# A change to a kernel

A Trainium2 kernel in raw Bass. Each change is traced through the code before it is run; then its result is given, and at the end why.

## The inputs

The reference program's inputs, by name, type and shape:

~~~text
x: float32 [3125, 64]
src: int32 [103125]
dst: int32 [103125]
edge_attr_64: float32 [103125, 64]
edge_attr_9: float32 [103125, 9]
L0_gnn_W_l: float32 [64, 64]
L0_gnn_b_l: float32 [64]
L0_gnn_W_r: float32 [64, 64]
L0_gnn_gamma: float32 [64]
L0_gnn_beta: float32 [64]
L1_gnn_W: float32 [64, 64]
L1_gnn_b: float32 [64]
L2_gnn_Wq: float32 [64, 128]
L2_gnn_Cqk: float32 [64, 9, 128]
L2_gnn_Cv: float32 [64, 9, 128]
L2_gnn_k_w1: float32 [64, 64]
L2_gnn_k_b1: float32 [64]
L2_gnn_k_w2: float32 [64, 128]
L2_gnn_k_b2: float32 [128]
L2_gnn_v_w1: float32 [64, 64]
L2_gnn_v_b1: float32 [64]
L2_gnn_v_w2: float32 [64, 128]
L2_gnn_v_b2: float32 [128]
L2_gnn_W_out: float32 [128, 64]
L2_gnn_W_self: float32 [64, 64]
L2_gnn_gamma: float32 [64]
L2_gnn_beta: float32 [64]
L3_gnn_W_msg: float32 [128, 64]
L3_gnn_b_msg: float32 [64]
L3_gnn_W_upd: float32 [128, 64]
L3_gnn_b_upd: float32 [64]
~~~

## The kernel

This version passes the check below. Parts that the changes do not touch are left out, as marked.

~~~python
from contextlib import ExitStack
import concourse.bass as bass
from concourse import mybir
F32 = mybir.dt.float32
F32R = mybir.dt.float32r
BF16 = mybir.dt.bfloat16
FP16 = mybir.dt.float16
I32 = mybir.dt.int32
ALU = mybir.AluOpType
ACT = mybir.ActivationFunctionType
AX_X = mybir.AxisListType.X
P = 128
D = 64
N = 3125
E = 103125
TG = 4
GE = TG * P
# ... lines 18 to 26 left out
KC = 5
# ... lines 28 to 30 left out
COLG = 32
# ... lines 32 to 57 left out
    def sem(self, name):
        handle = self.nc.alloc_semaphore(f"{self.name}_{name}")
        self.sems.append(handle)
        return handle
    def sb(self, name, shape, dt=F32):
        return self.ctx.enter_context(self.nc.sbuf_tensor(f"{self.name}_{name}", shape, dt))
# ... lines 64 to 73 left out
def split_rows(eng, step, pieces, rows, rest, first, last):
    eng.tensor_copy(pieces[:, :, 0:D], rows).then_inc(step, 1)
    eng.wait_ge(step, first + 1)
    eng.tensor_tensor(rest, rows, pieces[:, :, 0:D], ALU.subtract).then_inc(step, 1)
    eng.wait_ge(step, first + 2)
    eng.tensor_copy(pieces[:, :, D:2 * D], rest).then_inc(step, 1)
    eng.wait_ge(step, first + 3)
    eng.tensor_tensor(pieces[:, :, 3 * D:4 * D], rest, pieces[:, :, D:2 * D], ALU.subtract).then_inc(last, 1)
def setup(nc, dram, sb):
    with ExitStack() as ctx:
        ph = Phase(nc, ctx, "setup")
# ... lines 85 to 109 left out
        paths = {name: ph.sb(name, [P, KC - 1, HD]) for name in ("L2_Cqk", "L2_Cv")}
# ... lines 111 to 154 left out
        for rows in (slice(0, D), slice(D, P)):
# ... lines 156 to 163 left out
        for name, half in (("L2_Cqk", slice(0, D)), ("L2_Cv", slice(D, P))):
            loads.append((paths[name][:], dram[name][0:(KC - 1) * P, :].rearrange("(c p) o -> p c o", p=P)))
            loads.append((sb["L2_C_last"][half, :], dram[name][(KC - 1) * P:, :]))
# ... lines 167 to 182 left out
        def _(act):
# ... lines 184 to 190 left out
            nc.scalar.copy(sb["win_base"][0:1, :], turn_ps[0:1, 0:GK * P]).then_inc(copied, 1)
            act.wait_ge(turned, 2)
            for s in range(SLOTS):
                nc.scalar.copy(sb["lo_tab"][:, s, :], lo_ps[s][:].rearrange("p k g -> p (k g)")).then_inc(copied, 1)
            act.wait_ge(padded, 64)
        @block.gpsimd
        def _(pool):
# ... lines 198 to 209 left out
            pool.memset(sb["ident"][:], 0.0).then_inc(ident_zero, 1)
# ... lines 211 to 216 left out
            pool.affine_select(out=sb["ident"][:], in_=sb["ident"][:], compare_op=ALU.not_equal, fill=1.0,
# ... lines 218 to 227 left out
        def _(pe):
# ... lines 229 to 235 left out
            for k in range(GK):
                mm = nc.tensor.matmul(turn_ps[0:1, k * P:(k + 1) * P], win_base[:, k:k + 1], sb["ident"][:],
# ... lines 238 to 248 left out
            for s in range(SLOTS):
                for k in range(GK):
                    mm = nc.tensor.transpose(lo_ps[s][:, k, :], lo_f[:, k, s, :], sb["ident"][:])
# ... lines 252 to 254 left out
            for s in range(SLOTS):
                for k in range(GK):
                    mm = nc.tensor.transpose(key_ps[s][:, k, :], off[:, k, s, :], sb["ident"][:])
                mm.then_inc(turned, 1)
        @block.vector
        def _(dve):
# ... lines 261 to 328 left out
            dve.tensor_reduce(head[:], sb["ident"][:].rearrange("p (d h) -> p h d", h=H), AX_X, ALU.add).then_inc(headed, 1)
# ... lines 330 to 336 left out
            for k, name in enumerate(("L2_Cqk", "L2_Cv")):
# ... lines 338 to 350 left out
            for k in range(2):
                cols = slice(k * half, (k + 1) * half)
# ... lines 353 to 382 left out
def window_starts(nc, sb, group):
    last = min(group + LOADED, NG)
    return nc.values_load_multi_w_load_instructions(
        sb["win_base"][0:1, group:last], engines=[mybir.EngineType.DVE], min_val=0, max_val=(NWIN - 1) * W,
        skip_runtime_bounds_check_because="each base was clamped to the last window when it was made")[1]
def add_group(nc, dve, sums, group, bases, added, tables):
    i = group % CGR
    turns = len(tables)
    if group >= turns:
        dve.wait_ge(added, group - turns + 1)
    window = tables[group % turns][:, :, bass.ds(bases[group % LOADED], W)]
    return dve.tensor_tensor(window, window, sums[:, :, i * W:(i + 1) * W], ALU.add)
def count_and_sum(nc, dram, sb):
    with ExitStack() as ctx:
        ph = Phase(nc, ctx, "count")
# ... lines 398 to 405 left out
        bank = [ph.ps(f"bank{b}", [P, 512]) for b in range(4)]
# ... lines 407 to 434 left out
        def _(pe):
            def apply(j, hi):
                if hi == 0:
# ... lines 438 to 440 left out
                cols = sb["chunk"][j % KEPT][:, hi, :]
                nc.tensor.matmul(sums[j % 2][:, 0, 0:CCOL], sb["pieces"][:, hi, 0:2 * D], cols, start=(hi == 0),
                                 stop=(hi == HB - 1))
                mm = nc.tensor.matmul(sums[j % 2][:, 1, 0:CCOL], sb["pieces"][:, hi, 2 * D:4 * D], cols,
                                      start=(hi == 0), stop=(hi == HB - 1))
                if hi == HB - 1:
                    mm.then_inc(applied, 1)
            for g in range(NG):
# ... lines 449 to 452 left out
                for s in range(SLOTS):
                    mm = nc.tensor.matmul(bank[g % 4][:, 0:KEYS], lo_hot[g % RING][:, s, :], key_hot[g % RING][:, s, :],
# ... lines 455 to 458 left out
            for hi in range(HB):
                apply(CHUNKS - 1, hi)
        @block.scalar
        def _(act):
            def tally_of(j, hi):
                if hi == 0:
                    act.wait_ge(evacuated, CGR * (j + 1))
                n = HB * j + hi
                if n >= 4:
                    act.wait_ge(tallied, n - 3)
                nc.scalar.activation(junk[:, n % 4, :], sb["chunk"][j % KEPT][:, hi, :], ACT.Copy,
                                     accum_out=tally[:, hi, j:j + 1]).then_inc(tallied, 1)
            for g in range(NG):
# ... lines 472 to 477 left out
                nc.scalar.copy(sb["chunk"][j % KEPT][:, :, i * W:(i + 1) * W],
                               bank[g % 4][:, 0:KEYS].rearrange("p (h w) -> p h w", w=W)).then_inc(evacuated, 1)
                if j >= 1 and i < HB:
                    tally_of(j - 1, i)
            for hi in range(HB):
                tally_of(CHUNKS - 1, hi)
# ... lines 484 to 490 left out
def weighted_sum(nc, dram, sb):
    with ExitStack() as ctx:
        ph = Phase(nc, ctx, "sum1")
# ... lines 494 to 533 left out
        def _(pe):
            pe.wait_ge(pieces_done, 1)
            for j in range(CHUNKS):
# ... lines 537 to 539 left out
                for hi in range(HB):
                    cols = sb["chunk"][j % KEPT][:, hi, :]
                    nc.tensor.matmul(sums[j % 2][:, 0, 0:CCOL], sb["pieces"][:, hi, 0:2 * D], cols, start=(hi == 0),
                                     stop=(hi == HB - 1))
                    mm = nc.tensor.matmul(sums[j % 2][:, 1, 0:CCOL], sb["pieces"][:, hi, 2 * D:4 * D], cols,
                                          start=(hi == 0), stop=(hi == HB - 1))
# ... lines 546 to 561 left out
    mm = nc.tensor.matmul(ps[:, 0:whole * D], ones, t[:, a:a + whole, :].rearrange("p b d -> p (b d)"),
                          start=(k == 0), stop=False)
    if k == len(SPANS) - 1:
        mm = nc.tensor.matmul(ps[:, 0:D], ones[0:LAST, :], t[0:LAST, HB - 1, :], start=False, stop=True)
    return mm
class Norm:
    def __init__(self, nc, ph, sb):
        self.nc, self.sb = nc, sb
# ... lines 570 to 592 left out
    def batch_dve(self, h, sum_ps, sq_ps, gamma):
# ... lines 594 to 596 left out
        dve.tensor_reduce(f[:, 0, :], sum_ps[:, 0:width].rearrange("p (b d) -> p d b", d=D), AX_X, ALU.add
# ... lines 598 to 642 left out
def layer0(nc, sb):
    with ExitStack() as ctx:
        ph = Phase(nc, ctx, "layer0")
# ... lines 646 to 651 left out
        sum_ps, sq_ps = ph.ps("sum_ps", [P, 512]), ph.ps("sq_ps", [P, 512])
# ... lines 653 to 655 left out
        def _(pe):
            for k, (a, b) in enumerate(SPANS):
                for i in range(b - a):
                    cols = slice((a + i) * P, (a + i + 1) * P)
# ... lines 660 to 671 left out
                if k >= 1:
                    norm.batch_sums(h, sum_ps, k - 1)
            norm.batch_sums(h, sum_ps, len(SPANS) - 1)
            norm.batch_square_sums(sq_ps)
        @block.vector
        def _(dve):
# ... lines 678 to 689 left out
            norm.batch_dve(h, sum_ps, sq_ps, sb["L0_gamma"][:])
# ... lines 691 to 704 left out
def turn_and_project(nc, sb, x, ready, weight, turned, evicted, made, x_ps, y_ps, freed):
# ... lines 706 to 714 left out
    for q, (a, b) in enumerate(QUADS):
# ... lines 716 to 719 left out
        for i in range(b - a):
            mm = nc.tensor.transpose(x_ps[q % 2][0:D, i * P:(i + 1) * P], x[:, a + i, :], sb["ident"][:])
# ... lines 722 to 725 left out
def layer1(nc, dram, sb):
    with ExitStack() as ctx:
        ph = Phase(nc, ctx, "layer1")
# ... lines 729 to 739 left out
        def _(pe):
            for k, (a, b) in enumerate(SPANS):
                pe.wait_ge(merged, k + 1)
                for i in range(b - a):
                    cols = slice((a + i) * P, (a + i + 1) * P)
# ... lines 745 to 750 left out
        def _(dve):
            for k, (a, b) in enumerate(SPANS):
                cols = slice(a * P, b * P)
# ... lines 754 to 770 left out
        def _(act):
            norm.layer_act(x)
            for q, (a, b) in enumerate(QUADS):
                act.wait_ge(turned, q + 1)
                nc.scalar.copy(sb["x_t"][:, a * P:b * P], x_ps[q % 2][0:D, 0:(b - a) * P]).then_inc(evicted, 1)
# ... lines 776 to 784 left out
def layer2(nc, dram, sb):
    with ExitStack() as ctx:
        ph = Phase(nc, ctx, "layer2")
# ... lines 788 to 801 left out
        sum_ps = ph.ps("sum_ps", [P, 512])
# ... lines 803 to 807 left out
        def _(pe):
# ... lines 809 to 812 left out
            def turn(q):
# ... lines 814 to 816 left out
                for i in range(b - a):
                    mm = nc.tensor.transpose(row_ps[q % 2][:, i * P:(i + 1) * P], acc[:, (a + i) * P:(a + i + 1) * P],
                                             sb["ident"][:])
                mm.then_inc(acc_turned, 1)
            def back(q):
# ... lines 822 to 825 left out
                for i in range(b - a):
                    mm = nc.tensor.transpose(back_ps[q % 2][:, i * P:(i + 1) * P], weighted[q % 2][:, i, :],
                                             sb["ident"][:])
# ... lines 829 to 842 left out
            for q in range(len(QUADS) + 1):
                if q < len(QUADS):
                    back(q)
# ... lines 846 to 850 left out
            for k in range(len(SPANS)):
                mm = column_sums(nc, sb["ones"][:], h, sum_ps, k)
# ... lines 853 to 856 left out
        def _(dve):
# ... lines 858 to 864 left out
            dve.tensor_scalar(flat, den_ps[:, 0:HB * H], H / COLG, 1e-16, ALU.mult, ALU.add).then_inc(shifted, 1)
# ... lines 866 to 883 left out
            norm.batch_dve(h, sum_ps, den_ps, sb["L2_gamma"][:])
# ... lines 885 to 894 left out
                                  sb["L3_b_msg"][:].unsqueeze(1).to_broadcast([P, b - a, D]), ALU.add).then_inc(y_out, 1)
        @block.scalar
        def _(act):
            for q, (a, b) in enumerate(QUADS):
                act.wait_ge(turned_back, q + 1)
                if q >= 2:
                    act.wait_ge(out_done, q - 1)
                nc.scalar.copy(acc_n[q % 2][:, 0:(b - a) * P], back_ps[q % 2][:, 0:(b - a) * P]).then_inc(acc_out, 1)
            norm.batch_act(h)
            norm.layer_act(x)
            for q, (a, b) in enumerate(QUADS):
                act.wait_ge(turned, q + 1)
                nc.scalar.copy(sb["x_t"][:, a * P:b * P], row_ps[q % 2][0:D, 0:(b - a) * P]).then_inc(evicted, 1)
        @block.sync
        def _(sp):
            sp.dma_start(x[:], dram["x_twice"][0:HB * P, 0:D].rearrange("(b p) f -> p b f", p=P)).then_inc(loaded, 16)
            sp.wait_ge(y_out, len(QUADS))
            for half, name in enumerate(("a_rows", "b_rows")):
                sp.dma_start(dram[name][0:HB * P, :].rearrange("(b p) f -> p b f", p=P),
                             ab[:, :, half * D:(half + 1) * D]).then_inc(stored, 16)
            sp.wait_ge(stored, 32)
def layer3(nc, sb, out):
    with ExitStack() as ctx:
        ph = Phase(nc, ctx, "layer3")
        near_done, far_done, scaled, joined, x_sum, stored = (
            ph.sem(n) for n in ("near_done", "far_done", "scaled", "joined", "x_sum", "stored"))
        norm = Norm(nc, ph, sb)
        h = ph.sb("h", [P, HB, D])
        near = [ph.ps(f"near{k}", [P, 512]) for k in range(4)]
        far = [ph.ps(f"far{k}", [P, 512]) for k in range(4)]
        block = ctx.enter_context(nc.Block())
        x = sb["x_rows"]
        @block.tensor
        def _(pe):
            for k, (a, b) in enumerate(SPANS):
                for i in range(b - a):
                    mm = nc.tensor.matmul(near[k][:, i * D:(i + 1) * D], sb["acc"][0:D, (a + i) * P:(a + i + 1) * P],
                                          sb["L3_W_upd_a"][:], start=True, stop=True)
                mm.then_inc(near_done, 1)
                nc.tensor.matmul(far[k][:, 0:(b - a) * D], sb["ones"][0:1, :], across(sb["L3_b_upd"][:], k)[0:1, :, :],
                                 start=True, stop=False)
                for i in range(b - a):
                    mm = nc.tensor.matmul(far[k][:, i * D:(i + 1) * D], sb["x_t"][:, (a + i) * P:(a + i + 1) * P],
                                          sb["L3_W_upd_x"][:], start=False, stop=(i == b - a - 1))
                mm.then_inc(far_done, 1)
        @block.vector
        def _(dve):
            for k, (a, b) in enumerate(SPANS):
                dve.wait_ge(near_done, k + 1)
                dve.tensor_tensor(h[:, a:b, :], by_block(near[k], k), per_node(sb["rec_rows"], k), ALU.mult
                                  ).then_inc(scaled, 1)
                dve.wait_ge(scaled, k + 1)
                dve.wait_ge(far_done, k + 1)
                dve.tensor_tensor(h[:, a:b, :], h[:, a:b, :], by_block(far[k], k), ALU.add).then_inc(joined, 1)
                dve.wait_ge(joined, k + 1)
                dve.scalar_tensor_tensor(out=x[:, a:b, :], in0=h[:, a:b, :], scalar=0.0, in1=x[:, a:b, :],
                                         op0=ALU.max, op1=ALU.add).then_inc(x_sum, 1)
            norm.layer_dve(x, x_sum, 0)
        @block.scalar
        def _(act):
            norm.layer_act(x)
        @block.sync
        def _(sp):
            for k, (a, b) in enumerate(SPANS):
                sp.wait_ge(norm.x_done, k + 1)
                full = min(b, HB - 1)
                sp.dma_start(out[a * P:full * P, :].rearrange("(b p) f -> p b f", p=P), x[:, a:full, :]).then_inc(stored, 16)
            sp.dma_start(out[(HB - 1) * P:N, :], x[0:LAST, HB - 1, :]).then_inc(stored, 16)
            sp.wait_ge(stored, 16 * (len(SPANS) + 1))
def attention_loop(nc, dram, sb):
    with ExitStack() as ctx:
        ph = Phase(nc, ctx, "attn")
        two = range(2)
        idx_ready = [ph.sem(f"idx_ready{p}") for p in two]
        rows_in = [ph.sem(f"rows_in{p}") for p in two]
        feat_in = [ph.sem(f"feat_in{p}") for p in two]
        sh_in = [ph.sem(f"sh_in{p}") for p in two]
# ... lines 972 to 985 stand in the diff
        COPIES = 1 + TG
        pool_go, pe_go = ph.sem("pool_go"), ph.sem("pe_go")
        idx = [ph.sb(f"idx{p}", [P, TG], I32) for p in two]
        rows = [ph.sb(f"rows{p}", [P, TG, 2 * D]) for p in two]
        feat = [ph.sb(f"feat{p}", [P, GE // 2]) for p in two]
        sh = [ph.sb(f"sh{p}", [P, KC, GE]) for p in two]
        dst = [ph.sb(f"dst{p}", [P, GE]) for p in two]
        qwin = [ph.sb(f"qwin{p}", [P, TG, HD]) for p in two]
        xt = [ph.sb(f"xt{p}", [P, GE]) for p in two]
        z = ph.sb("z", [P, 2, GE])
        z_last = [ph.sb(f"z_last{p}", [P, GE]) for p in two]
        z_hi = [ph.sb(f"z_hi{p}", [P, KC - 1, GE], F32R) for p in two]
        z_lo = [ph.sb(f"z_lo{p}", [P, KC - 1, GE], F32R) for p in two]
        hid = [ph.sb(f"hid{p}", [P, GE]) for p in two]
        wk = ph.sb("wk", [P, GE])
        wv = ph.sb("wv", [P, GE])
        pick = [ph.sb(f"pick{p}", [P, TG, P]) for p in two]
        onehot = [ph.sb(f"onehot{p}", [P, TG, P]) for p in two]
        u = ph.sb("u", [P, GE])
        vw = [ph.sb(f"vw{p}", [P, GE]) for p in two]
        vx = ph.sb("vx", [P, GE])
        mask = [ph.sb(f"mask{p}", [P, GE + 1]) for p in two]
# ... lines 1008 to 1013 stand in the diff
        sums = [ph.sb(f"sums{p}", [P, 2, TG, P]) for p in two]
        b_xt, b_hid_vt, b_q, b_wk_sum, b_wv_den, b_k, b_v, b_attn = (
            ph.ps(n, [P, 512]) for n in ("b_xt", "b_hid_vt", "b_q", "b_wk_sum", "b_wv_den", "b_k", "b_v", "b_attn"))
        block = ctx.enter_context(nc.Block())
        def run_rounds(eng, prepare, body):
            prepare(0, 0, 0)
            body(0, 0, 0, True, True, False)
            body(1, 0, 1, True, True, True)
            body(2, 1, 0, True, True, True)
            body(3, 1, 1, True, True, True)
            with eng.Fori(2, G // 2 - 2) as n:
                for p in two:
                    body(2 * n + p, n, p, True, True, True)
            body(G - 4, G // 2 - 2, 0, True, True, True)
            body(G - 3, G // 2 - 2, 1, True, True, True)
            body(G - 2, G // 2 - 1, 0, True, True, True)
            body(G - 1, G // 2 - 1, 1, False, True, True)
            body(G, G // 2, 0, False, False, True)
        def after(g, n, p):
            return g + 1, n + p, 1 - p
        def is_first(g, k):
            return isinstance(g, int) and g == k
        def in_two(g, n, p):
            return g + 2, n + 1, p
        def has_two(g):
            return not isinstance(g, int) or g + 2 < G
        @block.scalar
        def _(act):
            def stage_idx(g, p):
                nc.scalar.copy(idx[p][:], sb["src_i"][:, bass.ds(TG * g, TG)]).then_inc(idx_ready[p], 1)
            def empty_num(g, p):
                act.wait_ge(sum_ps, g + 1)
                if not (is_first(g, 0) or is_first(g, 1)):
                    act.wait_ge(added, STEPS * (g - 1))
                nc.scalar.copy(sums[p][:, 0], b_wk_sum[:].rearrange("p (t c) -> p t c", t=TG)).then_inc(sum_sb, 1)
            def empty_den(p):
                for t in range(TG):
                    mine = slice(t * COLG, (t + 1) * COLG)
                    nc.scalar.copy(sums[p][mine, 1, t, :], b_wv_den[mine, t * P:(t + 1) * P]).then_inc(sum_sb, 1)
            def take_rows(g, n, p):
                act.wait_ge(xt_ps, g + 1)
                nc.scalar.copy(xt[p][:], b_xt[:]).then_inc(xt_sb, 1)
                stage_idx(g + 2, p)
            def make_onehot(g, p):
                if not (is_first(g, 0) or is_first(g, 1)):
                    act.wait_ge(sum_ps, g - 1)
                for t in range(TG):
                    nc.scalar.activation(onehot[p][:, t, :], sb["iota_row"][:], ACT.Abs, scale=-1.0,
                                         bias=sb["dst_local"][:, bass.ds(TG * g + t, 1)]).then_inc(apart, 1)
                act.wait_ge(apart, TG * (g + 1))
                nc.scalar.activation(onehot[p][:], onehot[p][:], ACT.Relu, scale=-1.0, bias=sb["ones"][:, 0:1]
                                     ).then_inc(onehot_ready, 1)
            def hidden(g, p):
                act.wait_ge(hid_ps, g + 1)
                for half, bank in enumerate((b_hid_vt, b_attn)):
# ... lines 1069 to 1075 stand in the diff
                if next:
                    high(g + 1, q, 0)
                    high(g + 1, q, 1)
                if not (is_first(g, 0) or is_first(g, 1)):
                    empty_den(p)
# ... lines 1081 to 1099 stand in the diff
                    take_rows(*in_two(g, n, p))
                if back:
                    empty_num(g - 1, q)
                if front:
                    act.wait_ge(shifted, 2 * g + 2)
                    nc.scalar.activation(ex[p][:], ex[p][:], ACT.Exp).then_inc(ex_sb, 1)
                if is_first(g, G):
                    empty_den(q)
            def first(g, n, p):
                take_rows(g, n, p)
                for c in range(3):
                    high(g, p, c)
                hidden(g, p)
                high(g, p, 3)
                take_rows(*after(g, n, p))
            stage_idx(0, 0)
            stage_idx(1, 1)
            act.wait_ge(dve_set, 6)
            run_rounds(act, first, body)
        @block.gpsimd
        def _(pool):
            def gather(g, n, p, first):
                pool.wait_ge(idx_ready[p], n + 1)
                if not first:
                    pool.wait_ge(xt_ps, g - 1)
                pool.sem_inc(pool_go, 1)
                for t in range(TG):
                    pool.indirect_dma_start(
                        rows[p][:, t, :], None, dram["x_twice"],
                        bass.IndirectOffsetOnAxis(ap=idx[p][:, t:t + 1], axis=0)).then_inc(rows_in[p], 16)
            def fade(g, p):
                base = nc.values_load_multi_w_load_instructions(
                    sb["dst_i"][0:1, bass.ds(TG * g, 1)], engines=[mybir.EngineType.Pool], min_val=0, max_val=PADN,
                    skip_runtime_bounds_check_because="dst holds node numbers below N, and PADN")[1][0]
                factor = ex[p][:, GE:GE + 1].unsqueeze(1).to_broadcast([P, 2, 1])
                pool.wait_ge(ex_sb, g + 1)
                pool.wait_ge(topped, min(g + 2, G) if isinstance(g, int) else g + 2)
                if not is_first(g, 0):
                    pool.wait_ge(added, STEPS * g)
                pool.sem_inc(pool_go, 1)
                first_col = sb["acc_den"][:, :, bass.ds(base, 1)]
                pool.tensor_tensor(first_col, first_col, factor, ALU.mult).then_inc(added, 1)
            def add(g, p):
                bases = window_bases(nc, mybir.EngineType.Pool, sb, TG * g)
                pool.wait_ge(sum_sb, COPIES * (g + 1))
                pool.wait_ge(low_ready, (KC - 1) * (min(g + 4, G) if isinstance(g, int) else g + 4))
                for t in range(TG):
                    pool.wait_ge(added, STEPS * g + t + 1)
                    pool.sem_inc(pool_go, 1)
                    window = sb["acc_den"][:, :, bass.ds(bases[t], P)]
                    pool.tensor_tensor(window, window, sums[p][:, :, t, :], ALU.add).then_inc(added, 1)
            pool.memset(sb["acc_den"][:], 0.0).then_inc(acc_clear, 1)
            for p in two:
                gather(p, 0, p, True)
            pool.wait_ge(acc_clear, 1)
            gather(2, 1, 0, False)
            gather(3, 1, 1, False)
            gather(4, 2, 0, False)
            fade(0, 0)
            gather(5, 2, 1, False)
            add(0, 0)
            fade(1, 1)
            gather(6, 3, 0, False)
            with pool.Fori(0, G // 2 - 4) as n:
                add(2 * n + 1, 1)
                fade(2 * n + 2, 0)
                gather(2 * n + 7, n + 3, 1, False)
                add(2 * n + 2, 0)
                fade(2 * n + 3, 1)
                gather(2 * n + 8, n + 4, 0, False)
            add(G - 7, 1)
            fade(G - 6, 0)
            gather(G - 1, G // 2 - 1, 1, False)
            for g in range(G - 6, G - 1):
                add(g, g % 2)
                fade(g + 1, (g + 1) % 2)
            add(G - 1, 1)
        @block.sync
        def _(sp):
            def load(g, n, p, first):
                edges = bass.ds(g * GE, GE)
                if not first:
                    sp.wait_ge(pick_ready, g - 1)
                sp.dma_start(dst[p][:], dram["dst_near"][bass.ds(g * GE, GE)].partition_broadcast(P)
                             ).then_inc(dst_in[p], 16)
                if not first:
                    sp.wait_ge(hid_ps, g - 1)
                for half in two:
                    sp.dma_start(feat[p][half * D:(half + 1) * D, :],
                                 dram["edge_feat"][:, bass.ds(g * GE + half * (GE // 2), GE // 2)]).then_inc(feat_in[p], 16)
                bases = window_bases(nc, mybir.EngineType.SP, sb, TG * g)
                if not first:
                    sp.wait_ge(z_ready, KC * (g - 1))
                for k in two:
                    sp.dma_start(sh[p][k * D:(k + 1) * D, :, :], dram["edge_sh"][k::2, edges].partition_broadcast(D)
                                 ).then_inc(sh_in[p], 16)
                if not first:
                    sp.wait_ge(q_ps, g - 1)
                for t in range(TG):
                    sp.dma_start(qwin[p][:, t, :], dram["q_rows"][bass.ds(bases[t], P), :]).then_inc(qwin_in[p], 16)
                if not first:
                    sp.wait_ge(topped, g - 1)
                sp.dma_start(mask[p][:, 0:GE], dram["dst_step"][bass.ds(g * GE, GE)].partition_broadcast(P)
                             ).then_inc(mask_in[p], 16)
            for p in two:
                load(p, 0, p, True)
            with sp.Fori(1, G // 2) as n:
                for p in two:
                    load(2 * n + p, n, p, False)
        @block.tensor
        def _(pe):
            def prepare(g, n, p):
                pe.wait_ge(rows_in[p], 64 * (n + 1))
                if not is_first(g, 0):
                    pe.wait_ge(xt_sb, g)
                for t in range(TG):
                    mm = nc.tensor.transpose(b_xt[:, t * P:(t + 1) * P], rows[p][:, t, :], sb["ident"][:])
                mm.then_inc(xt_ps, 1)
            def hidden(g, n, p):
                pe.wait_ge(feat_in[p], 32 * (n + 1))
                if not is_first(g, 0):
                    pe.wait_ge(hid_sb, 2 * g)
                if not (is_first(g, 0) or is_first(g, 1)):
                    pe.wait_ge(shifted, 2 * (g - 1))
                nc.tensor.matmul(b_hid_vt[:, 0:GE // 2], sb["L2_w1"][0:D, :], feat[p][0:D, :], start=True, stop=True)
                nc.tensor.matmul(b_attn[:, 0:GE // 2], sb["L2_w1"][D:P, :], feat[p][D:P, :], start=True,
                                 stop=True).then_inc(hid_ps, 1)
            def pick_q(g, n, p):
                pe.wait_ge(qwin_in[p], 64 * (n + 1))
                pe.wait_ge(pick_ready, g + 1)
                for t in range(TG):
                    mm = nc.tensor.matmul(b_q[:, t * P:(t + 1) * P], qwin[p][:, t, :], pick[p][:, t, :],
# ... lines 1232 to 1256 stand in the diff
                    pe.wait_ge(hid_sb, 2 * (g + 1))
                    if is_first(g, 1):
                        pe.wait_ge(w_sb, 2)
                    elif back:
                        pe.wait_ge(sum_sb, COPIES * (g - 1))
                        pe.sem_inc(pe_go, 1)
# ... lines 1263 to 1298 stand in the diff
                    mm.then_inc(sum_ps, 1)
            def first(g, n, p):
                prepare(g, n, p)
                hidden(g, n, p)
                pick_q(g, n, p)
                prepare(*after(g, n, p))
            run_rounds(pe, first, body)
        @block.vector
        def _(dve):
            dve.memset(run[1][:], LOWEST).then_inc(dve_set, 1)
            dve.memset(mask[0][:, GE:GE + 1], 0.0).then_inc(dve_set, 1)
            dve.memset(mask[1][:, GE:GE + 1], 0.0).then_inc(dve_set, 1)
            dve.memset(zero[:], 0.0).then_inc(dve_set, 1)
            for p in two:
                dve.memset(sums[p][:, 1], 0.0).then_inc(dve_set, 1)
            def backward(t, n):
                a = t[:]
                return bass.AP(a.tensor, a.offset + n - 1, [list(a.ap[0]), [-1, GE]])
            def make_pick(g, n, p):
                dve.wait_ge(dst_in[p], 16 * (n + 1))
                if not (is_first(g, 0) or is_first(g, 1)):
                    dve.wait_ge(q_ps, g - 1)
# ... lines 1321 to 1332 stand in the diff
                    dve.wait_ge(low_ready, (KC - 1) * g)
                dve.tensor_tensor(z[:, c % 2, :], xt[p][:], sh[p][:, c, :], ALU.mult).then_inc(z_ready, 1)
            def low(g, n, p, c):
                dve.wait_ge(high_sb, (KC - 1) * g + c + 1)
# ... lines 1337 to 1343 stand in the diff
                for c in range(KC - 3):
# ... lines 1345 to 1350 stand in the diff
                if not is_first(g, 0):
                    dve.wait_ge(vt_ps, g)
                dve.tensor_tensor(vx[:], ex[p][:, 0:GE], vw[p][:], ALU.mult).then_inc(vx_ready, 1)
            def maxima(g, n, p):
                q = 1 - p
                dve.wait_ge(attn_ps, g + 1)
                dve.wait_ge(mask_in[p], 16 * (n + 1))
                dve.tensor_tensor_scan(run[p][:], mask[p][:, 0:GE], b_attn[:], run[q][:, GE - 1:GE],
                                       ALU.add, ALU.max).then_inc(ran, 1)
                dve.wait_ge(ran, g + 1)
                dve.tensor_tensor_scan(backward(top, GE), backward(mask[p], GE + 1), backward(run[p], GE), LOWEST,
                                       ALU.add, ALU.max).then_inc(topped, 1)
                dve.wait_ge(topped, g + 1)
                if not (is_first(g, 0) or is_first(g, 1)):
                    dve.wait_ge(added, STEPS * (g - 2) + 1)
                dve.tensor_tensor(ex[p][:, 0:GE], b_attn[:], top[:], ALU.subtract).then_inc(shifted, 1)
                dve.scalar_tensor_tensor(out=ex[p][:, GE:GE + 1], in0=run[q][:, GE - 1:GE], scalar=top[:, 0:1],
                                         in1=zero[:], op0=ALU.subtract, op1=ALU.min).then_inc(shifted, 1)
            def body(g, n, p, next, front, back):
                if next:
                    split_begin(*after(g, n, p))
                if back:
# ... lines 1373 to 1382 stand in the diff
                    dve.tensor_tensor(u[:], b_k[:], wk[:], ALU.mult).then_inc(kw_ready, 1)
                    dve.wait_ge(q_ps, g + 1)
                    dve.wait_ge(kw_ready, g + 1)
                    dve.tensor_tensor(u[:], b_q[:], u[:], ALU.mult).then_inc(u_ready, 1)
# ... lines 1387 to 1399 stand in the diff
def message_loop(nc, dram, sb):
    with ExitStack() as ctx:
        ph = Phase(nc, ctx, "msg")
        two = range(2)
        idx_ready = [ph.sem(f"idx_ready{p}") for p in two]
        rows_in = [ph.sem(f"rows_in{p}") for p in two]
        dst_in = [ph.sem(f"dst_in{p}") for p in two]
        bwin_in = [ph.sem(f"bwin_in{p}") for p in two]
        pick_ready, onehot_ready, picked, pre_ready, msg_ready, sums_ready, added, pool_go, acc_clear = (
            ph.sem(n) for n in ("pick_ready", "onehot_ready", "picked", "pre_ready", "msg_ready", "sums_ready", "added",
                                "pool_go", "acc_clear"))
        idx = [ph.sb(f"idx{p}", [P, TG], I32) for p in two]
        rows = [ph.sb(f"rows{p}", [P, TG, D]) for p in two]
        dst = [ph.sb(f"dst{p}", [P, TG, P]) for p in two]
        bwin = [ph.sb(f"bwin{p}", [P, TG, D]) for p in two]
        pick = [ph.sb(f"pick{p}", [P, TG, P]) for p in two]
        onehot = [ph.sb(f"onehot{p}", [P, TG, P]) for p in two]
        pre = [ph.sb(f"pre{p}", [P, TG, D]) for p in two]
        msg = [ph.sb(f"msg{p}", [P, TG, D]) for p in two]
        at_dst = [ph.ps(f"at_dst{p}", [P, 512]) for p in two]
        sums = [ph.ps(f"sums{p}", [P, TG, P]) for p in two]
        block = ctx.enter_context(nc.Block())
        def is_first(g, k):
            return isinstance(g, int) and g == k
        def run_steps(eng, step):
            for g in range(4):
                step(g, g // 2, g % 2)
            with eng.Fori(2, G // 2 - 1) as n:
                for p in two:
                    step(2 * n + p, n, p)
            step(G - 2, G // 2 - 1, 0)
            step(G - 1, G // 2 - 1, 1, last=True)
        @block.scalar
        def _(act):
            def stage(g, p):
                nc.scalar.copy(idx[p][:], sb["src_i"][:, bass.ds(TG * g, TG)]).then_inc(idx_ready[p], 1)
            def relu(g, p, first):
                act.wait_ge(pre_ready, g + 1)
                if not first:
                    act.wait_ge(sums_ready, g - 1)
                nc.scalar.activation(msg[p][:], pre[p][:], ACT.Relu).then_inc(msg_ready, 1)
            for p in two:
                stage(p, p)
            for p in two:
                relu(p, p, True)
                stage(p + 2, p)
            with act.Fori(1, G // 2 - 1) as n:
                for p in two:
                    relu(2 * n + p, p, False)
                    stage(2 * n + p + 2, p)
            for p in two:
                relu(G - 2 + p, p, False)
        @block.gpsimd
        def _(pool):
            def gather(g, n, p, first):
                pool.wait_ge(idx_ready[p], n + 1)
                if not first:
                    pool.wait_ge(pre_ready, g - 1)
                pool.sem_inc(pool_go, 1)
                for t in range(TG):
                    pool.indirect_dma_start(
                        rows[p][:, t, :], None, dram["a_rows"],
                        bass.IndirectOffsetOnAxis(ap=idx[p][:, t:t + 1], axis=0)).then_inc(rows_in[p], 16)
            for p in two:
                gather(p, 0, p, True)
            with pool.Fori(1, G // 2) as n:
                for p in two:
                    gather(2 * n + p, n, p, False)
        @block.sync
        def _(sp):
            def load(g, p, first):
                if not first:
                    sp.wait_ge(pick_ready, g - 1)
                sp.dma_start(dst[p][:].rearrange("p t e -> p (t e)"),
                             dram["dst_near"][bass.ds(g * GE, GE)].partition_broadcast(P)).then_inc(dst_in[p], 16)
                if not first:
                    sp.wait_ge(picked, g - 1)
# ... lines 1477 to 1510 left out
        def _(dve):
            def make_pick(g, n, p):
                dve.wait_ge(dst_in[p], 16 * (n + 1))
                dve.tensor_scalar(pick[p][:].rearrange("p t e -> p (t e)"), dst[p][:].rearrange("p t e -> p (t e)"),
                                  sb["iota_col"][:, 0:1], None, ALU.is_equal).then_inc(pick_ready, 1)
# ... lines 1516 to 1537 left out
            def step(g, n, p, last=False):
                join(g, n, p)
                if not last:
                    make_pick(g + 1, n + p, 1 - p)
# ... lines 1542 to 1547 left out
            make_pick(0, 0, 0)
# ... lines 1549 to 1551 left out
def program(nc, dram, out):
    Phase.sems.clear()
    with ExitStack() as ctx:
        sb = {}
# ... lines 1556 to 1562 left out
        table("ident", [P, P])
# ... lines 1564 to 1583 left out
        for name in ("L2_Cqk_hi", "L2_Cqk_lo", "L2_Cv_hi", "L2_Cv_lo"):
            table(name, [P, KC - 1, HD], F32R)
        table("L2_C_last", [P, HD])
# ... lines 1587 to 1632 left out
def kernel(**inputs):
# ... lines 1634 to 1641 left out
    arrays = {
# ... lines 1643 to 1653 left out
        "L2_Cqk": a["L2_gnn_Cqk"].transpose(1, 0, 2).reshape(S_SH * D, HD),
# ... lines 1655 to 1660 left out
    for name in ("L2_Cqk", "L2_Cv", "L2_k_w2", "L2_v_w2", "L2_k_b2", "L2_v_b2", "L2_Wq"):
# ... lines 1662 to 1671 left out
~~~

## The check

Each version is built for the chip and then run in the instruction-level simulator with its race detector on. The run must end, and the outputs must be finite and agree with the reference within bounds. A version can fail by a data race, a semaphore race, a deadlock, NaN or inf, wrong values, a read of memory that it has not written, or a refusal by the build. The simulator fills memory that was never written with NaN and refuses most reads of bytes that still belong to an earlier tile.

## Change 1, to the kernel above

~~~diff
--- before.py
+++ after.py
@@ -972,14 +972,14 @@
         dst_in = [ph.sem(f"dst_in{p}") for p in two]
         mask_in = [ph.sem(f"mask_in{p}") for p in two]
         qwin_in = [ph.sem(f"qwin_in{p}") for p in two]
-        xt_ps, hid_ps, q_ps, w_ps, k_ps, v_ps, vt_ps, attn_ps, sum_ps = (
-            ph.sem(n) for n in ("xt_ps", "hid_ps", "q_ps", "w_ps", "k_ps", "v_ps", "vt_ps", "attn_ps", "sum_ps"))
+        xt_ps, hid_ps, q_ps, w_ps, k_ps, v_ps, vt_ps, et_ps, attn_ps, sum_ps = (
+            ph.sem(n) for n in ("xt_ps", "hid_ps", "q_ps", "w_ps", "k_ps", "v_ps", "vt_ps", "et_ps", "attn_ps", "sum_ps"))
         (pick_ready, z_ready, low_ready, ran, topped, shifted, onehot_ready, kw_ready, u_ready, vw_ready,
          dve_set) = (
             ph.sem(n) for n in ("pick_ready", "z_ready", "low_ready", "ran", "topped", "shifted", "onehot_ready",
                                 "kw_ready", "u_ready", "vw_ready", "dve_set"))
-        xt_sb, hid_sb, w_sb, ex_sb, vt_sb, sum_sb, high_sb, apart = (
-            ph.sem(n) for n in ("xt_sb", "hid_sb", "w_sb", "ex_sb", "vt_sb", "sum_sb", "high_sb", "apart"))
+        xt_sb, hid_sb, w_sb, ex_sb, vt_sb, et_sb, packed, sum_sb, high_sb, apart = (
+            ph.sem(n) for n in ("xt_sb", "hid_sb", "w_sb", "ex_sb", "vt_sb", "et_sb", "packed", "sum_sb", "high_sb", "apart"))
         vx_ready = ph.sem("vx_ready")
         added, acc_clear = ph.sem("added"), ph.sem("acc_clear")
         STEPS = 1 + TG
@@ -1008,6 +1008,7 @@
         run = [ph.sb(f"run{p}", [P, GE]) for p in two]
         top = ph.sb("top", [P, GE])
         ex = [ph.sb(f"ex{p}", [P, GE + 1]) for p in two]
+        ex_packed = ph.sb("ex_packed", [P, P])
         zero = ph.sb("zero", [P, 1])
         vt = ph.sb("vt", [P, TG, HD])
         et = ph.sb("et", [P, TG, COLG])
@@ -1069,7 +1070,7 @@
                     nc.scalar.activation(hid[p][:, half * (GE // 2):(half + 1) * (GE // 2)], bank[:, 0:GE // 2], ACT.Relu,
                                          bias=sb["L2_b1"][:, 0:1]).then_inc(hid_sb, 1)
             def high(g, p, c):
-                act.wait_ge(z_ready, KC * g + c + 2)
+                act.wait_ge(z_ready, KC * g + c + 1)
                 nc.scalar.copy(z_hi[p][:, c, :], z[:, c % 2, :]).then_inc(high_sb, 1)
             def body(g, n, p, next, front, back):
                 q = 1 - p
@@ -1081,19 +1082,22 @@
                 if next:
                     high(g + 1, q, 2)
                     hidden(g + 1, q)
+                    high(g + 1, q, 3)
                 if front:
                     act.wait_ge(w_ps, g + 1)
                     if not is_first(g, 0):
                         act.wait_ge(vw_ready, g)
                     nc.scalar.activation(wk[:], b_wk_sum[:], ACT.Identity, bias=sb["L2_k_b2"][:, 0:1]).then_inc(w_sb, 1)
-                if next:
-                    high(g + 1, q, 3)
                 if front:
                     nc.scalar.activation(wv[:], b_wv_den[:], ACT.Identity, bias=sb["L2_v_b2"][:, 0:1]).then_inc(w_sb, 1)
                 if back:
+                    for t in range(TG):
+                        mine = slice(t * COLG, (t + 1) * COLG)
+                        nc.scalar.copy(ex_packed[mine, :], ex[q][mine, t * P:(t + 1) * P]).then_inc(packed, 1)
                     act.wait_ge(vt_ps, g)
                     nc.scalar.copy(vt[:], b_hid_vt[:].rearrange("p (t c) -> p t c", t=TG)).then_inc(vt_sb, 1)
-                    nc.scalar.copy(et[:], b_wv_den[:].rearrange("p (t c) -> p t c", t=TG)[:, :, 0:COLG]).then_inc(vt_sb, 1)
+                    act.wait_ge(et_ps, g)
+                    nc.scalar.copy(et[:], b_wv_den[:, 0:TG * COLG].rearrange("p (t c) -> p t c", t=TG)).then_inc(et_sb, 1)
                 if front:
                     make_onehot(g, p)
                 if has_two(g):
@@ -1232,25 +1236,25 @@
                                           start=True, stop=True)
                 mm.then_inc(q_ps, 1)
             def last_part(g, p):
-                pe.wait_ge(z_ready, KC * g + 1)
+                pe.wait_ge(z_ready, KC * (g + 1))
                 if not is_first(g, 0):
                     pe.wait_ge(vw_ready, g)
-                nc.tensor.matmul(b_k[:], sb["L2_C_last"][0:D, :], z_last[p][0:D, :], start=True, stop=False)
-                nc.tensor.matmul(b_v[:], sb["L2_C_last"][D:P, :], z_last[p][D:P, :], start=True, stop=False)
-            def split_product(bank, name, g, p, waits):
+                nc.tensor.matmul(b_k[:], sb["L2_C_last"][0:D, :], z_last[p][0:D, :], start=False, stop=True)
+                return nc.tensor.matmul(b_v[:], sb["L2_C_last"][D:P, :], z_last[p][D:P, :], start=True, stop=False)
+            def split_product(bank, name, g, p, first):
                 hi, lo = sb[name + "_hi"], sb[name + "_lo"]
                 for c in range(KC - 1):
-                    if waits:
+                    if first:
                         pe.wait_ge(low_ready, (KC - 1) * g + c + 1)
-                    nc.tensor.matmul(bank[:], hi[:, c, :], z_hi[p][:, c, :], start=False, stop=False)
+                    nc.tensor.matmul(bank[:], hi[:, c, :], z_hi[p][:, c, :], start=(first and c == 0), stop=False)
                     nc.tensor.matmul(bank[:], lo[:, c, :], z_hi[p][:, c, :], start=False, stop=False)
-                    mm = nc.tensor.matmul(bank[:], hi[:, c, :], z_lo[p][:, c, :], start=False, stop=(c == KC - 2))
+                    mm = nc.tensor.matmul(bank[:], hi[:, c, :], z_lo[p][:, c, :], start=False,
+                                          stop=(not first and c == KC - 2))
                 return mm
             def body(g, n, p, next, front, back):
                 q = 1 - p
                 if front:
-                    last_part(g, p)
-                    split_product(b_k, "L2_Cqk", g, p, True).then_inc(k_ps, 1)
+                    split_product(b_k, "L2_Cqk", g, p, True)
                 if next:
                     hidden(*after(g, n, p))
                 if front:
@@ -1263,36 +1267,38 @@
                     nc.tensor.matmul(b_wk_sum[:], sb["L2_w2"][0:D, :], hid[p][0:D, :], start=True, stop=True)
                     nc.tensor.matmul(b_wv_den[:], sb["L2_w2"][D:P, :], hid[p][D:P, :], start=True,
                                      stop=True).then_inc(w_ps, 1)
+                    last_part(g, p).then_inc(k_ps, 1)
                     split_product(b_v, "L2_Cv", g, p, False).then_inc(v_ps, 1)
                 if back:
                     pe.wait_ge(vx_ready, g)
-                    if front:
-                        pe.wait_ge(w_sb, 2 * (g + 1))
-                    else:
-                        pe.wait_ge(sum_sb, COPIES * (g - 1))
                     if next:
                         pe.wait_ge(hid_sb, 2 * (g + 2) - 1)
                     for t in range(TG):
-                        nc.tensor.transpose(b_hid_vt[:, t * P:(t + 1) * P], vx[:, t * P:(t + 1) * P], sb["ident"][:])
-                    for t in range(TG):
-                        mm = nc.tensor.transpose(b_wv_den[:, t * P:(t + 1) * P], ex[q][:, t * P:(t + 1) * P],
-                                                 sb["ident"][:])
+                        mm = nc.tensor.transpose(b_hid_vt[:, t * P:(t + 1) * P], vx[:, t * P:(t + 1) * P], sb["ident"][:])
                     mm.then_inc(vt_ps, 1)
                 if front:
                     pe.wait_ge(u_ready, g + 1)
                     if next:
                         pe.wait_ge(hid_sb, 2 * (g + 2))
                     nc.tensor.matmul(b_attn[:], sb["head_sum"][:], u[:], start=True, stop=True).then_inc(attn_ps, 1)
+                if back:
+                    if front:
+                        pe.wait_ge(w_sb, 2 * (g + 1))
+                    else:
+                        pe.wait_ge(sum_sb, COPIES * (g - 1))
+                    pe.wait_ge(packed, TG * g)
+                    nc.tensor.transpose(b_wv_den[:, 0:P], ex_packed[:], sb["ident"][:]).then_inc(et_ps, 1)
                 if next:
                     pick_q(*after(g, n, p))
                 if has_two(g):
                     prepare(*in_two(g, n, p))
                 if back:
-                    pe.wait_ge(vt_sb, 2 * g)
+                    pe.wait_ge(vt_sb, g)
                     pe.wait_ge(onehot_ready, g)
                     for t in range(TG):
                         nc.tensor.matmul(b_wk_sum[:, t * P:(t + 1) * P], vt[:, t, :], onehot[q][:, t, :],
                                          start=True, stop=True)
+                    pe.wait_ge(et_sb, g)
                     for t in range(TG):
                         mm = nc.tensor.matmul(b_wv_den[t * COLG:(t + 1) * COLG, t * P:(t + 1) * P], et[:, t, :],
                                               onehot[q][:, t, :], start=True, stop=True)
@@ -1321,12 +1327,13 @@
                 dve.tensor_scalar(pick[p][:].rearrange("p t e -> p (t e)"), dst[p][:], sb["iota_col"][:, 0:1], None,
                                   ALU.is_equal).then_inc(pick_ready, 1)
             def make_last(g, n, p):
-                dve.wait_ge(sh_in[p], 32 * (n + 1))
-                dve.wait_ge(xt_sb, g + 1)
                 if not (is_first(g, 0) or is_first(g, 1)):
                     dve.wait_ge(k_ps, g - 1)
                 dve.tensor_tensor(z_last[p][:], xt[p][:], sh[p][:, KC - 1, :], ALU.mult).then_inc(z_ready, 1)
             def make(g, n, p, c):
+                if c == 0:
+                    dve.wait_ge(sh_in[p], 32 * (n + 1))
+                    dve.wait_ge(xt_sb, g + 1)
                 if c >= 2:
                     dve.wait_ge(low_ready, (KC - 1) * g + c - 1)
                 elif not is_first(g, 0):
@@ -1337,7 +1344,6 @@
                 dve.tensor_tensor(z_lo[p][:, c, :], z[:, c % 2, :], z_hi[p][:, c, :].bitcast(F32),
                                   ALU.subtract).then_inc(low_ready, 1)
             def split_begin(*group):
-                make_last(*group)
                 make(*group, 0)
                 make(*group, 1)
             def split_end(*group):
@@ -1345,6 +1351,8 @@
                     low(*group, c)
                     make(*group, c + 2)
                 low(*group, KC - 3)
+                make_last(*group)
+                low(*group, KC - 2)
             def weigh(g, p):
                 dve.wait_ge(ex_sb, g + 1)
                 dve.wait_ge(vw_ready, g + 1)
@@ -1373,10 +1381,6 @@
                     weigh(g - 1, 1 - p)
                 if next:
                     split_end(*after(g, n, p))
-                if has_two(g):
-                    make_pick(*in_two(g, n, p))
-                if next:
-                    low(*after(g, n, p), KC - 2)
                 if front:
                     dve.wait_ge(k_ps, g + 1)
                     dve.wait_ge(w_sb, 2 * g + 1)
@@ -1387,13 +1391,14 @@
                     dve.wait_ge(v_ps, g + 1)
                     dve.wait_ge(w_sb, 2 * g + 2)
                     dve.tensor_tensor(vw[p][:], b_v[:], wv[:], ALU.mult).then_inc(vw_ready, 1)
+                if has_two(g):
+                    make_pick(*in_two(g, n, p))
                 if front:
                     maxima(g, n, p)
             def first(g, n, p):
                 make_pick(g, n, p)
                 split_begin(g, n, p)
                 split_end(g, n, p)
-                low(g, n, p, KC - 2)
                 make_pick(*after(g, n, p))
             dve.wait_ge(dve_set, 6)
             run_rounds(dve, first, body)
~~~

### Trace

1. The hunks, in order.
- Semaphores: `et_ps`, `et_sb` and `packed` are added.
- Buffers: `ex_packed` [P, P] fp32 is added, 512 bytes per partition.
- `high`: it waits for `KC * g + c + 1` instead of `+ 2`.
- ACT body: `high(g + 1, q, 3)` moves before wk. Four copies from `ex[q]` into `ex_packed` are added. `et` is now read from `b_wv_den[:, 0:128]` after `et_ps`, and increments `et_sb`.
- PE `last_part` and `split_product`: b_k is opened by the split and closed by the last part, while b_v keeps its old order.
- PE body: `last_part` follows the w matmuls. One transpose of `ex_packed` after the attn matmul replaces four transposes of `ex[q]`. The waits on `vt_sb` and `et_sb` are split.
- DVE: `make_last` moves to the end of `split_end`, `low(KC - 2)` moves into `split_end`, and `make_pick` moves after vw.

2. z_ready counts. For group g the order is now make 0, 1, 2, 3, last, giving 5g+1 to 5g+5. `high` for c waits 5g+c+1, which is exactly its own make. `last_part` waits 5(g+1), which is the last one. SP's `sp.wait_ge(z_ready, KC * (g - 1))` before loading sh of group g covers all five reads of group g-2. xt[p] is rewritten by `take_rows(*in_two(...))` in ACT body g, after `high(g + 1, q, 3)` has waited for 5(g+1)+4, which is above 5g+5. The waits on sh_in and xt_sb moved to c == 0, ahead of every reader. The counts agree.

3. z slots. make c=2 waits low_ready 4g+1, so low 0 has read slot 0. Each low waits high_sb 4g+c+1, so ACT has read the slot too. low 3 follows make_last and needs high 3, which needs only make 3. There is no cycle here.

4. Is b_k overwritten while DVE still reads group g-1? The old `vw_ready` wait stood ahead of the first b_k write; now `split_product(b_k, ..., True)` waits only on low_ready, and DVE issues those lows before its b_k read. PE body g-1, however, executed `pe.wait_ge(u_ready, g + 1)`, which is u_ready g in terms of body g. u_ready g follows kw_ready g, the read of b_k. PE therefore cannot enter body g too early.

5. Accumulation flags. For b_k: c=0 hi has start=True, the others False, and last_part has start=False, stop=True. For b_v: last_part has start=True, then the split has start=(False and ...) and stops at c=3. No other matmul touches either bank in between; w1 and w2 go to b_hid_vt, b_attn, b_wk_sum and b_wv_den. b_v's first write follows vw_ready g. k_ps sits on the b_v matmul issued after the closing b_k matmul. The Trainium skill's TensorE page states that matmuls complete in program order, so k_ps covers b_k. z_last[p] is rewritten after k_ps g-1, which covers both of its reads.

6. z_hi and z_lo in the unwaited b_v split. The lows of the group were awaited in the b_k split. Their next overwrite, group g+2 in body g+1, follows DVE's v_ps g+1 wait in body g. This is ordered.

7. b_hid_vt and b_wv_den. vx transposes write b_hid_vt after hid_sb 2(g+2)-1; with next false, hid_sb 2G or the previous vt_sb has been awaited. The packed transpose writes b_wv_den after w_sb 2(g+1), or after sum_sb 5(G-1) in body G. vt_sb now gains one per body, and PE waits g. et_sb is awaited before the den matmuls overwrite the bank. The w matmuls of body g+1 come after w_sb 2(g+1) in body g, and body 1 has `pe.wait_ge(w_sb, 2)`.

8. Values of the packing. Before, et[e, t, c] was ex[c, tP+e], c below 32; now it is ex[32t+c, tP+e]. Do these agree? `head` reduces ident by "p (d h) -> p h d", so the head index runs fastest. Pool's `fade` already scales den row 32t+c by `ex[p]` row 32t+c, which is right only if the 32-row blocks repeat the heads. The lines that build head_sum are left out, but these two places are consistent with equal values.

9. Deadlock. DVE body g: make_pick of g+2 waits q_ps g+1, from PE body g-1. PE pick_q(g+1) in body g needs pick_ready g+2, from DVE body g-1. ACT's `et_ps` wait needs u_ready g+1, hence k_ps, w_sb 2g+1 and q_ps, all earlier in ACT's order or independent of it. `packed` comes before both ACT waits. ACT high 3 ahead of wk needs DVE's weigh(g-1), whose vt_ps g-1 and ex_sb g belong to body g-1, and DVE does not need wk before split_end. Pool's low_ready wait sees increments no later than before relative to the maxima. No cycle is found.

10. The new ACT read: `nc.scalar.copy(ex_packed[mine, :], ex[q][mine, t * P:(t + 1) * P])`. The writer of ex[q] is the ACT Exp of body g-1, with `.then_inc(ex_sb, 1)`. Formerly PE read it, after vx_ready g, which follows DVE's `dve.wait_ge(ex_sb, g + 1)`. Now writer and reader share an engine. Is there a wait between them? A write followed by a dependent read on one engine is not made safe by issue order: the Trainium skill's VectorE page reports stale same-engine reads without a semaphore, naming a ScalarE accumulator output too, and notes that one intervening DVE op removed it. This kernel itself puts `act.wait_ge(apart, TG * (g + 1))` between its Abs and Relu on ACT.

11. Trips for that question.
- Middle body g: `high(g + 1, q, 2)` waits z_ready 5(g+1)+3. That make is issued by DVE after weigh(g-1), which waited ex_sb g. Ordered.
- Body G-1 (next False): `empty_den(p)` is issued after the Exp of body G-2 and raises sum_sb to 5(G-2). PE waits that before its w matmuls, and ACT waits w_ps G. ScalarE is strict FIFO, so this chain follows the Exp. Ordered, if finishing in order is granted.
- Body G, `body(G, G // 2, 0, False, False, True)`: next False skips every `high` and `hidden`; front False skips the w_ps and vw_ready waits. ACT runs Exp of group G-1 (end of body G-1), then `empty_den(p)`, four copies with no wait, then the four packing copies of ex[1]. The first wait is `act.wait_ge(vt_ps, g)`, after the packing. Nothing waits on ex_sb G.

12. Can something in body G-1 stand in? Its empty_num precedes the Exp, and the wait on shifted 2G precedes the Exp. Only the four empty_den copies lie between, and they carry increments that ACT never awaits before packing. The read of ex[1] therefore has only queue order behind the Exp's write. On hardware four operations may hide it, but the race check asks for an ordering.

13. Other accesses to ex_packed. Its rewrite in body g+1 follows ACT's `et_ps` wait in body g, so PE's read is done. DVE's rewrite of ex[q] in maxima(g+1) follows attn_ps g+2, issued after PE waited `packed` 4g. The four copies start at partitions 0, 32, 64 and 96, fp32 in SBUF, which is legal. They fill all 128 rows before the transpose.

14. Weighing: values, counts, banks and progress close. One gap remains, the last round's read of ex[1] by ACT after its own Exp with no wait between. It is there on every schedule, since the code path is fixed. The forecast is a data race in body G; the doubt is whether the detector accepts same-engine order with four operations between.

Verdict before the run: it fails with a data race (chance of passing: 30 in 100).

### Result

The version failed with a data race.

~~~text
RaceCondition: Single-core race (core 0)
READ(attn_ex1) without proper synchronization with prior op WRITE(attn_ex1) which is Activation instruction #6334, but this READ is only synchronized with Activation instructions through #6331.
Prior Instruction I-17949 : ACT Activation wait:S[attn_shifted]>=404 out=[dt.float32@attn_ex1_set:[[513, 128], [1, 513]]] in=[dt.float32@attn_ex1_set:[[513, 128], [1, 513]], 0, 1, 0] func=ActivationFunctionType.Exp  update:S[attn_ex_sb]++1
Current Instruction I-17954 : ACT TensorCopy out=[dt.float32@attn_ex_packed_set:[[128, 32], [1, 128]]] in=[dt.float32@attn_ex1_set:[[513, 32], [1, 128]]]  update:S[attn_packed]++1
~~~

## Trying a fix

Step 14 found it: the message's wait `attn_shifted>=404` marks Exp #6334 as group 201's, and I-17954, the first copy from `attn_ex1` into `attn_ex_packed`, is synchronized only through #6331. ACT must await `ex_sb` at `g` before packing; PE and DVE waits come too late.

~~~diff
--- before.py
+++ after.py
@@ -1094,4 +1094,6 @@
                     for t in range(TG):
                         mine = slice(t * COLG, (t + 1) * COLG)
+                        if t == 0:
+                            act.wait_ge(ex_sb, g)
                         nc.scalar.copy(ex_packed[mine, :], ex[q][mine, t * P:(t + 1) * P]).then_inc(packed, 1)
                     act.wait_ge(vt_ps, g)
~~~

The Exp of group g-1 raises `ex_sb` to g, so the wait before the first packing copy orders all four behind it in every body. ACT issued that Exp one body earlier, so the wait cannot deadlock, and the next increment is ACT's own, after the wait. The risk left is what the race hid in the final drain or in the values, notably the left-out `head_sum`; the counts traced for `packed`, `et_ps` and `et_sb` close. Chance of passing: 89 in 100.

The patched version passed the check.

The pass confirms that the one wait closes the race and that no second fault shows in the drain or the values; the patched version was not run on a chip. It cures the fault with a true ordering. Every part of the change stays. In middle bodies `high(g + 1, q, 2)` already brought the order, and in body G-1 the waits on `sum_sb` and `w_ps` did; only in body G does ACT give up issuing the packing before its Exp has completed. No other printed place needs mending.

## Why change 1 failed

Off TensorE, program order on one engine is not synchronization: a read of bytes that the same engine wrote needs an explicit drain of that engine between the two, or a wait that is met only after the write has completed, on the write's own semaphore or through a chain of waits that starts at the write or at a later operation of its engine. That program order is not enough comes from the message. Before the change PE read ex[q] after `pe.wait_ge(vx_ready, g)`, which follows DVE's wait on `ex_sb`.

Whether a chip would be harmed is unclear. The Trainium skill's VectorE page measured stale reads between consecutive operations, and one intervening DVE op removed them. Four ACT copies intervene here.

The trace in hindsight. The forecast of a data race in body G was right. Steps 11, 12 and 14 decided it.

Step 11 is false in "Nothing waits on ex_sb G": DVE's `weigh(g - 1, 1 - p)` in body G waits `ex_sb` for G, and so does Pool's `fade` for group G-1. What matters is that ACT itself has no such wait before its packing.

The result settles step 14's doubt: the checker does not accept same-engine order across four operations. The report names the last Exp, which agrees with step 11's finding that middle bodies are ordered. Step 8 leaned on the left-out head_sum lines; the pass of the patched version supports its values in the simulator.

To carry over. When a read moves onto the engine that wrote the bytes, find between the two, in every body, an explicit drain of that engine or a wait that can be met only once the write has completed, directly or through other engines, above all the last round, where flags remove the waits that covered it by chance.
